# A change to a kernel

A Trainium2 kernel in raw Bass. Each change is traced through the code before it is run; then its result is given, and at the end why.

## The inputs

The reference program's inputs, by name, type and shape:

~~~text
L0_attn_x: float32 [2, 1024, 512]
L0_attn_Wq: float32 [512, 512]
L0_attn_Wk: float32 [512, 512]
L0_attn_Wv: float32 [512, 512]
L0_attn_Wg: float32 [512, 512]
L0_attn_Wo: float32 [512, 512]
L0_attn_gamma: float32 [512]
L0_attn_beta: float32 [512]
L0_ffn_base_w: float32 [512, 512]
L0_ffn_base_b: float32 [512]
L0_ffn_router_w: float32 [8, 512]
L0_ffn_router_b: float32 [8]
L0_ffn_lora_A: float32 [8, 512, 16]
L0_ffn_lora_B: float32 [8, 16, 512]
L1_attn_Wq: float32 [512, 512]
L1_attn_Wk: float32 [512, 512]
L1_attn_Wv: float32 [512, 512]
L1_attn_Wo: float32 [512, 512]
L1_attn_Wbeta: float32 [512, 16]
L1_attn_ln_w: float32 [16, 32]
L1_attn_ln_b: float32 [16, 32]
L1_attn_Wg1: float32 [512, 32]
L1_attn_Wg2: float32 [32, 512]
L1_attn_norm_w: float32 [512]
L1_ffn_gate_weight: float32 [16, 512]
L1_ffn_e_score_correction_bias: float32 [16]
L1_ffn_gate_proj: float32 [16, 352, 512]
L1_ffn_up_proj: float32 [16, 352, 512]
L1_ffn_down_proj: float32 [16, 512, 352]
L1_ffn_shared_gate_w: float32 [704, 512]
L1_ffn_shared_up_w: float32 [704, 512]
L1_ffn_shared_down_w: float32 [512, 704]
~~~

## The kernel

This version passes the check below. Parts that the changes do not touch are left out, as marked.

~~~python
from contextlib import ExitStack
import numpy as np
import concourse.bass as bass
from concourse import mybir
ALU = mybir.AluOpType
ACT = mybir.ActivationFunctionType
F32 = mybir.dt.float32
F32R = mybir.dt.float32r
U32 = mybir.dt.uint32
AX = mybir.AxisListType.X
P = 128
B, L, D, H = 2, 1024, 512, 16
DH = D // H
KC = D // P
NT = L // P
HG = P // DH
# ... lines 17 to 20 left out
TTT = 16
NCH = P // TTT
# ... lines 23 to 39 left out
class Phase:
# ... lines 41 to 48 left out
    def sb(self, name, shape, dt=F32):
        return self.stack.enter_context(self.nc.sbuf_tensor(f"{self.name}_{name}", shape, dt))
    def sb2(self, name, shape, dt=F32):
        return [self.sb(f"{name}{b}", shape, dt) for b in range(2)]
# ... lines 53 to 56 left out
        self.nc.clear_and_free_semaphores([s.sem for s in self.counters])
# ... lines 58 to 63 left out
        last = pe.matmul(out, hi(c), wlo(c), start=False, stop=stop and c == n - 1, skip_group_check=True)
# ... lines 65 to 100 left out
        self.eps = eps
# ... lines 102 to 138 left out
        self.nc, self.eps = nc, eps
# ... lines 140 to 160 left out
def gated_recurrence(nc, K, bank, a):
# ... lines 162 to 168 left out
    ph = Phase(nc, "gla")
# ... lines 170 to 198 left out
    with nc.Block() as block:
# ... lines 200 to 254 left out
        def _(act):
# ... lines 256 to 279 left out
            def values(n):
                act.wait_ge(s["v"], n + 1)
                if n >= 2:
                    act.wait_ge(s["y"], n - 1)
                nc.scalar.copy(V[n % 2][:], PJ[1][:]).then_inc(s["V"], 1)
# ... lines 285 to 349 left out
        def _(dve):
# ... lines 351 to 395 left out
            def masked(n):
                dve.wait_ge(s["A"], n + 1)
                if n:
                    dve.wait_ge(s["y"], n)
                for j in MASKS:
                    nc.vector.tensor_tensor(Am[:, j], BK[j][:, 0:KC * SUB].rearrange(chunks, c=KC),
                                            causal[:].unsqueeze(1).to_broadcast([P, KC, SUB]), ALU.mult).then_inc(s["Am"], 1)
# ... lines 403 to 450 left out
        def _(pe):
            def project(n, m):
                name, made = (("Wg", "z"), ("Wv", "v"), ("Wq", "q"), ("Wk", "k"))[m]
# ... lines 454 to 573 left out
def lora_and_projections(nc, K, bank, a):
# ... lines 575 to 582 left out
    ph = Phase(nc, "ffn")
    LOADS = 4
# ... lines 585 to 597 left out
    q3, kn, sq, sg = ph.sb2("q3", [P, D]), ph.sb2("kn", [P, D]), ph.sb2("sq", [P, D]), ph.sb2("sg", [P, D])
    qe, one = ph.sb2("qe", [P, D]), ph.sb("one", [P, 1])
    kw = ph.sb2("kw", [P, 6, H])
    te = ph.sb2("te", [P, HG, KC, DH + 1])
# ... lines 602 to 604 left out
    kk, own = ph.sb2("kk", [P, D]), ph.sb("own", [P, HG])
# ... lines 606 to 620 left out
    consts = ph.counter("consts", 16 * 8)
# ... lines 622 to 626 left out
    with nc.Block() as block:
        def rows(name, i, b):
            return a[name][bass.ds((i * 2 + (b - 2)) * P, P), :]
        def place(b, i):
            n = 2 * i - 1 - b
            return n % LOADS, n // LOADS + 1
# ... lines 633 to 653 left out
                sp.wait_ge(s["kk"][b].sem, s["kk"][b].now(i))
# ... lines 655 to 660 left out
                sp.dma_start(rows("te", i, b), te[b][:].rearrange("p j g d -> p (j g d)")).then_inc(s["te_out"][b].sem, 16)
# ... lines 662 to 677 left out
        def _(pool):
# ... lines 679 to 686 left out
            def rates(b, i):
                pool.wait_ge(s["eta"][b].sem, s["eta"][b].now(i))
                sig = kw[b][:, 5].rearrange("p (g j) -> p g j", g=KC)
                pool.wait_ge(s["te_out"][b].sem, s["te_out"][b].last(i))
                nc.gpsimd.tensor_tensor(te[b][:, :, :, DH].rearrange("p j g -> p g j"), sig, sig,
                                        ALU.add).then_inc(s["eta2"][b].sem, 1)
            def goals(b, i):
                pool.wait_ge(s["te"][b].sem, s["te"][b].now(i))
# ... lines 695 to 712 left out
        def _(act):
# ... lines 714 to 730 left out
            def features_and_rates(b, i):
                act.wait_ge(s["bg"][b].sem, s["bg"][b].now(i))
                nc.scalar.copy(g1[b][:], bk[b][1][:, H:H + DH]).then_inc(s["g1"][b].sem, 1)
                act.wait_ge(s["eta2"][b].sem, s["eta2"][b].last(i))
                nc.scalar.activation(kw[b][:, 5], bk[b][1][:, 0:H], ACT.Exp, scale=-1.0).then_inc(s["eta_e"][b].sem, 1)
            def keys_squared(b, i):
                act.wait_ge(s["k"][b].sem, s["k"][b].now(i))
                nc.scalar.activation(sq[b][:], bk[b][3][:], ACT.Square).then_inc(s["sq"][b].sem, 1)
            def keys_root(b, i):
# ... lines 740 to 742 left out
                nc.scalar.activation(kw[b][:, 2], kw[b][:, 1], ACT.Exp, scale=-0.5).then_inc(s["kn3"][b].sem, 1)
            def sigmoid(b, i, dst, src, e, log, made):
                nc.scalar.activation(dst[:], src, ACT.Exp, scale=-1.0).then_inc(s[e][b].sem, 1)
                act.wait_ge(s[e][b].sem, s[e][b].now(i))
                nc.scalar.activation(dst[:], dst[:], ACT.Ln, bias=one[:, 0:1]).then_inc(s[log][b].sem, 1)
                act.wait_ge(s[log][b].sem, s[log][b].now(i))
                nc.scalar.activation(dst[:], dst[:], ACT.Exp, scale=-1.0).then_inc(s[made][b].sem, 1)
# ... lines 750 to 753 left out
            def gate_features(b, i):
                act.wait_ge(s["g1Tp"][b].sem, s["g1Tp"][b].now(i))
                nc.scalar.copy(g1T[b][:], bk[b][1][0:DH, FULL_RATE:FULL_RATE + P]).then_inc(s["g1T"][b].sem, 1)
            def keys_turned(b, i):
# ... lines 758 to 761 left out
                nc.scalar.copy(kk[b][:].rearrange("p (j g d) -> p g j d", j=HG, d=DH), by_chunk(kn[b][:])).then_inc(s["kk"][b].sem, 1)
# ... lines 763 to 797 left out
        def _(dve):
            dve.wait_ge(consts.sem, consts.now(1))
            def trail_x1(b, i):
                dve.wait_ge(s["x1h"][b].sem, s["x1h"][b].now(i))
                nc.vector.tensor_tensor(x1l[b][:].rearrange("p c t -> p (c t)"), bk[b][3][:],
                                        x1h[b][:].bitcast(F32).rearrange("p c t -> p (c t)"), ALU.subtract).then_inc(s["x1l"][b].sem, 1)
# ... lines 804 to 806 left out
            def route(b, i):
# ... lines 808 to 818 left out
                links.step(dve, nc.vector.tensor_reduce(tot[b][:, 0:1], ex[b][:], AX, ALU.add))
                links.step(dve, nc.vector.reciprocal(tot[b][:, 1:2], tot[b][:, 0:1]))
                links.step(dve, nc.vector.tensor_scalar(ex[b][:], ex[b][:], tot[b][:, 1:2], 2.0, ALU.mult, ALU.mult))
                nc.vector.tensor_tensor(mid[b][:].rearrange("p (e r) -> p e r", e=EXPERTS),
                                        bk[b][1][:, 0:P].rearrange("p (e r) -> p e r", e=EXPERTS),
                                        ex[b][:].unsqueeze(2).to_broadcast([P, EXPERTS, RANK]), ALU.mult).then_inc(s["mid"][b].sem, 1)
            def trail_mid(b, i):
                dve.wait_ge(s["mh"][b].sem, s["mh"][b].now(i))
                nc.vector.tensor_tensor(ml[b][:], bk[b][3][:, 0:P], mh[b][:].bitcast(F32), ALU.subtract).then_inc(s["ml"][b].sem, 1)
# ... lines 828 to 836 left out
            def trail_x2(b, i):
                dve.wait_ge(s["x2h"][b].sem, s["x2h"][b].now(i))
                nc.vector.tensor_tensor(xl[b][:].rearrange("p c t -> p (c t)"), bk[b][0][:],
                                        xh[b][:].bitcast(F32).rearrange("p c t -> p (c t)"), ALU.subtract).then_inc(s["x2l"][b].sem, 1)
            def keys(b, i):
                dve.wait_ge(s["sq"][b].sem, s["sq"][b].now(i))
                links.step(dve, nc.vector.tensor_reduce(kw[b][:, 0], heads_of(sq[b][:]), AX, ALU.add))
                nc.vector.tensor_scalar(kw[b][:, 0], kw[b][:, 0], 1e-6, None, ALU.add).then_inc(s["kn1"][b].sem, 1)
                dve.wait_ge(s["kn3"][b].sem, s["kn3"][b].now(i))
                links.step(dve, nc.vector.tensor_tensor(kw[b][:, 3], kw[b][:, 2], kw[b][:, 2], ALU.mult))
                links.step(dve, nc.vector.tensor_tensor(kw[b][:, 3], kw[b][:, 3], kw[b][:, 0], ALU.mult))
                links.step(dve, nc.vector.tensor_scalar(kw[b][:, 3], kw[b][:, 3], -0.5, 1.5, ALU.mult, ALU.add))
                links.step(dve, nc.vector.tensor_tensor(kw[b][:, 4], kw[b][:, 3], kw[b][:, 2], ALU.mult))
                dve.wait_ge(s["kk"][b].sem, s["kk"][b].last(i))
                step("kn", b, i, nc.vector.tensor_tensor(heads_of(kn[b][:]), heads_of(bk[b][3][:]),
                                                      kw[b][:, 4].unsqueeze(2).to_broadcast([P, H, DH]), ALU.mult))
            def gates(b, i):
                dve.wait_ge(s["eta_e"][b].sem, s["eta_e"][b].now(i))
                links.step(dve, nc.vector.tensor_scalar(kw[b][:, 5], kw[b][:, 5], 1.0, None, ALU.add))
                nc.vector.reciprocal(kw[b][:, 5], kw[b][:, 5]).then_inc(s["eta"][b].sem, 1)
            def queries(b, i):
                dve.wait_ge(s["qe"][b].sem, s["qe"][b].now(i))
                dve.wait_ge(s["stored"][b].sem, s["stored"][b].last(i))
                nc.vector.tensor_tensor(q3[b][:], bk[b][2][:], qe[b][:], ALU.mult).then_inc(s["q3"][b].sem, 1)
            def targets(b, i):
# ... lines 862 to 864 left out
                nc.vector.tensor_tensor(te[b][:, :, :, 0:DH].rearrange("p j g d -> p g j d"), by_chunk(bk[b][0][:]),
                                        by_chunk(kn[b][:]), ALU.subtract).then_inc(s["te"][b].sem, 1)
            def means(b, i):
                dve.wait_ge(s["tw"][b].sem, s["tw"][b].now(i))
                links.step(dve, nc.vector.tensor_reduce(tm[b][:].rearrange("p j g -> p (j g)"), te[b][:, :, :, 0:DH].rearrange("p j g d -> p (j g) d"), AX, ALU.add))
# ... lines 870 to 872 left out
            for front, back, before in ORDER:
# ... lines 874 to 883 left out
                if back:
                    keys(*back)
# ... lines 886 to 889 left out
                if back:
                    if back[1] < NT:
                        trail_x1(back[0], back[1] + 1)
                    queries(*back)
        @block.tensor
        def _(pe):
            pe.wait_ge(consts.sem, consts.now(1))
            def turn(b, i, src, dst, got, made):
                pe.wait_ge(s[got][b].sem, s[got][b].now(i))
                turned(b, src, dst, made)
            def turned(b, src, dst, made):
                for c in range(KC):
                    last = pe.transpose(dst[:, c * P:(c + 1) * P], src[:, c * P:(c + 1) * P], ident[:])
                last.then_inc(s[made][b].sem, 1)
# ... lines 904 to 912 left out
            def rates(b, i):
                pe.wait_ge(s["x1l"][b].sem, s["x1l"][b].now(i))
                pe.wait_ge(s["kT"][b].sem, s["kT"][b].last(i))
                times(bk[b][1][:, 0:FULL_RATE], x1h[b], x1l[b], "AR").then_inc(s["lm"][b].sem, 1)
# ... lines 917 to 937 left out
            def gate_out(b, i):
                pe.wait_ge(s["te"][b].sem, s["te"][b].now(i))
# ... lines 940 to 942 left out
            for front, back, before in ORDER:
                if front:
                    rates(*front)
# ... lines 946 to 948 left out
                    b, i = before
                    gate_out(b, i)
                    turn(b, i, q3[b], bk[b][2], "q3", "qTp")
                if back:
                    gates_and_keys(*back)
                if front:
                    lora_lead(*front)
                    base(*front)
                if back:
                    turn_gate(*back)
                if front:
                    lora(*front)
                if back:
                    b, i = back
                    times(bk[b][2][:], xh[b], xl[b], "Wq3").then_inc(s["q"][b].sem, 1)
                    if i < NT:
                        turn_x1(b, i + 1)
                    turn_keys(b, i)
                    times(bk[b][0][:], xh[b], xl[b], "Wv3").then_inc(s["v"][b].sem, 1)
    nc.clear_and_free_semaphores([links.sem])
    ph.end()
    top.close()
def ttt_recurrence(nc, K, bank, a):
# ... lines 972 to 980 stand in the diff
    zero = ph.sb("zero", [P, 2 * P])
    KQ = ph.sb2("KQ", [P, 2, B, ST, G, R64])
    kk = ph.sb2("kk", [P, ST, G, HG, DH])
    te = ph.sb2("te", [P, ST, G, DH + 1])
# ... lines 985 to 995 stand in the diff
        return n // ST % 2, n % ST
    def keys(n, g, b):
        f, r = place(n)
        return KQ[f][:, 0, b, r, g]
# ... lines 1000 to 1005 stand in the diff
        @block.sync
        def _(sp):
            for t, src in ((tri, K["tri"]), (seq, K["seq"]), (w_row, a["ln_w"])):
                sp.dma_start(t[:] if len(t.shape) < 3 else t[:].rearrange("p g d -> p (g d)"), src).then_inc(s["consts"], 16)
# ... lines 1010 to 1025 stand in the diff
                    for j in range(HG):
                        r = slice(b * R64 + j * TTT, b * R64 + (j + 1) * TTT)
# ... lines 1028 to 1034 stand in the diff
                        r = slice(b * R64 + j * TTT, b * R64 + (j + 1) * TTT)
                        sp.dma_start(dst[j], qh[i % 2][r].rearrange("t n g e -> t n (g e)")).then_inc(qh_out[i % 2], 16)
            load(0)
            load(1)
            for i in range(NI):
                store(i)
                if i + 2 < NI:
                    load(i + 2)
            for f in range(2):
                sp.wait_ge(qh_out[f], 16 * 8 * NI // 2)
        @block.gpsimd
        def _(pool):
            nc.gpsimd.memset(zero[:], 0.0).then_inc(s["zero"], 1)
            nc.gpsimd.memset(kk[0][:], 0.0).then_inc(cleared[0], 1)
            nc.gpsimd.memset(kk[1][:], 0.0).then_inc(cleared[1], 1)
# ... lines 1050 to 1085 stand in the diff
            dve.wait_ge(s["consts"], 16 * 3)
# ... lines 1087 to 1201 stand in the diff
    ph = Phase(nc, "out")
    wf, wh, wl = ph.sb("w_raw", [P, KC, D]), ph.sb("w_hi", [P, KC, D], F32R), ph.sb("w_lo", [P, KC, D], F32R)
    tb, ob, xb = bank[0:2], bank[2:5], bank[5:7]
    ident, norm_w = ph.sb("ident", [P, P]), ph.sb("norm_w", [P, KC])
    w_all, b_all = ph.sb("w_all", [P, D]), ph.sb("b_all", [P, D])
    eps6, eps5 = ph.sb("eps6", [P, 1]), ph.sb("eps5", [P, 1])
    LOADS = 4
    qh, q3, sg, x2 = ([ph.sb(f"{n}{k}", [P, D]) for k in range(LOADS)] for n in ("qh", "q3", "sg", "x2"))
    sq, so, xc, wg, qg = (ph.sb2(n, [P, D]) for n in ("sq", "so", "xc", "wg", "qg"))
    og = [ph.sb(f"og{k}", [P, D]) for k in range(3)]
    oh, ol = ph.sb2("oh", [P, KC, P], F32R), ph.sb2("ol", [P, KC, P], F32R)
    w = ph.sb2("w", [P, 6, H])
    st, mv = ph.sb2("st", [P, 6]), ph.sb2("mv", [P, 6])
    s = {n: nc.alloc_semaphore(name=f"out_{n}") for n in
         ("consts", "w_in", "wh", "wl", "eps", "wg", "qb", "qg", "sq", "s2", "sd", "rs", "t1", "t2", "og", "so", "s3", "sd2", "rs2", "o5", "oT",
          "oh", "ol", "o", "st", "mv", "sd3", "rs3", "nm", "x3", "x3T", "xh", "xl")}
    rows_in, x2_in = ([nc.alloc_semaphore(name=f"out_{n}{k}") for k in range(LOADS)] for n in ("rows_in", "x2_in"))
    stored = nc.alloc_semaphore(name="out_stored")
    def rows(name, n):
        return a[name][n * P:(n + 1) * P, :]
    def by_place(v):
        return v.rearrange("p (g j e) -> p j g e", g=KC, j=HG)
    def placed(v):
        return v.rearrange("p (j g e) -> p j g e", g=KC, j=HG)
    def each_head(v):
        return v.unsqueeze(2).to_broadcast([P, H, DH])
    with nc.Block() as block:
        @block.sync
        def _(sp):
            def load(n):
                if n >= LOADS:
                    sp.wait_ge(s["og"], n - LOADS + 1)
                for t, name in ((qh, "qh"), (sg, "sg"), (q3, "q3")):
# ... lines 1235 to 1240 left out
            for dst, src in ((w_all, a["w_all"]), (b_all, a["b_all"]), (norm_w, a["norm_w"]), (ident, K["ident"])):
                sp.dma_start(dst[:], src).then_inc(s["consts"], 16)
# ... lines 1243 to 1257 left out
        def _(pool):
            nc.gpsimd.memset(eps6[:], 1e-6).then_inc(s["eps"], 1)
            nc.gpsimd.memset(eps5[:], 1e-5).then_inc(s["eps"], 1)
            pool.wait_ge(s["consts"], 16 * 4)
# ... lines 1262 to 1270 left out
        def _(act):
            nc.scalar.preload_act_table_set("sqrt_and_others")
            def square(n):
                act.wait_ge(rows_in[n % LOADS], 48 * (n // LOADS + 1))
                if n >= 2:
                    act.wait_ge(s["s2"], n - 1)
                nc.scalar.activation(sq[n % 2][:], qh[n % LOADS][:], ACT.Square).then_inc(s["sq"], 1)
            def root(n, col, got, made):
                act.wait_ge(s[got], n + 1)
                nc.scalar.activation(w[n % 2][:, col + 1], w[n % 2][:, col], ACT.Sqrt, scale=1.0 / DH, bias=eps6[:, 0:1]).then_inc(s[made], 1)
            def square_out(n):
# ... lines 1282 to 1284 left out
                nc.scalar.activation(so[n % 2][:], og[n % 3][:], ACT.Square).then_inc(s["so"], 1)
            def lead(n):
# ... lines 1287 to 1289 left out
                nc.scalar.copy(oh[n % 2][:].rearrange("p c t -> p (c t)"), tb[n % 2][:]).then_inc(s["oh"], 1)
            def root_x(n):
                act.wait_ge(s["mv"], n + 1)
                nc.scalar.activation(mv[n % 2][:, 2:3], mv[n % 2][:, 1:2], ACT.Sqrt, bias=eps5[:, 0:1]).then_inc(s["sd3"], 1)
            def normed(n):
                act.wait_ge(s["nm"], n + 1)
                nc.scalar.activation(acc[:, n], ob[n % 3][:], ACT.Identity, scale=mv[n % 2][:, 3:4], bias=mv[n % 2][:, 4:5]).then_inc(s["x3"], 1)
            def column_lead(n):
                act.wait_ge(s["x3T"], n + 1)
                nc.scalar.copy(xh[:, :, n * P:(n + 1) * P], xb[n % 2][:].rearrange("p (c t) -> p c t", c=KC)).then_inc(s["xh"], 1)
            act.wait_ge(s["eps"], 2)
            square(0)
            square(1)
            root(0, 1, "s2", "sd")
            act.wait_ge(s["w_in"], 16)
            act.wait_ge(s["consts"], 16 * 4)
            for c in range(KC):
                nc.scalar.activation(wh[:, c], wf[:, c], ACT.Copy, scale=norm_w[:, c:c + 1]).then_inc(s["wh"], 1)
            square_out(0)
            root(0, 3, "s3", "sd2")
            for n in range(N + 2):
                if n >= 2:
                    normed(n - 2)
                if n + 1 < N:
                    root(n + 1, 1, "s2", "sd")
# ... lines 1315 to 1327 left out
        def _(dve):
# ... lines 1329 to 1331 left out
            def summed(n):
                dve.wait_ge(s["sq"], n + 1)
                nc.vector.tensor_reduce(w[n % 2][:, 1], heads_of(sq[n % 2][:]), AX, ALU.add).then_inc(s["s2"], 1)
            def gated(n):
                x = xc[n % 2]
                dve.wait_ge(s["sd"], n + 1)
                step("rs", n, nc.vector.reciprocal(w[n % 2][:, 0], w[n % 2][:, 2]))
                dve.wait_ge(rows_in[n % LOADS], 48 * (n // LOADS + 1))
                step("t1", n, nc.vector.tensor_tensor(heads_of(x[:]), heads_of(qh[n % LOADS][:]), each_head(w[n % 2][:, 0]), ALU.mult))
# ... lines 1341 to 1346 left out
            def summed_out(n):
                dve.wait_ge(s["so"], n + 1)
                nc.vector.tensor_reduce(w[n % 2][:, 3], heads_of(so[n % 2][:]), AX, ALU.add).then_inc(s["s3"], 1)
            def unit(n):
                dve.wait_ge(s["sd2"], n + 1)
                step("rs2", n, nc.vector.reciprocal(w[n % 2][:, 5], w[n % 2][:, 4]))
                nc.vector.tensor_tensor(heads_of(og[n % 3][:]), heads_of(og[n % 3][:]), each_head(w[n % 2][:, 5]), ALU.mult).then_inc(s["o5"], 1)
            def trail(n):
# ... lines 1355 to 1357 left out
                nc.vector.tensor_tensor(ol[n % 2][:].rearrange("p c t -> p (c t)"), tb[n % 2][:],
                                        oh[n % 2][:].bitcast(F32).rearrange("p c t -> p (c t)"), ALU.subtract).then_inc(s["ol"], 1)
# ... lines 1360 to 1365 left out
            def shift(n):
                dve.wait_ge(s["sd3"], n + 1)
                step("rs3", n, nc.vector.reciprocal(mv[n % 2][:, 3:4], mv[n % 2][:, 2:3]))
                nc.vector.tensor_scalar(mv[n % 2][:, 4:5], mv[n % 2][:, 0:1], mv[n % 2][:, 3:4], -1.0, ALU.mult, ALU.mult).then_inc(s["nm"], 1)
            def column_trail(n):
                dve.wait_ge(s["xh"], n + 1)
                nc.vector.tensor_tensor(xl[:, :, n * P:(n + 1) * P], xb[n % 2][:].rearrange("p (c t) -> p c t", c=KC),
                                        xh[:, :, n * P:(n + 1) * P].bitcast(F32), ALU.subtract).then_inc(s["xl"], 1)
            summed(0)
            gated(0)
            dve.wait_ge(s["consts"], 16 * 4)
            dve.wait_ge(s["w_in"], 16)
            for c in range(KC):
                dve.wait_ge(s["wh"], c + 1)
                nc.vector.scalar_tensor_tensor(wl[:, c], wf[:, c], norm_w[:, c:c + 1], wh[:, c].bitcast(F32), ALU.mult, ALU.subtract).then_inc(s["wl"], 1)
# ... lines 1381 to 1400 left out
        def _(pe):
            pe.wait_ge(s["consts"], 16 * 4)
            for n in range(N + 2):
# ... lines 1404 to 1417 left out
                if n < N:
# ... lines 1419 to 1421 left out
                    pe.matmul(ob[n % 3][:], ident[:], x2[n % LOADS][:], start=True, stop=False, skip_group_check=True)
# ... lines 1423 to 1427 left out
    nc.clear_and_free_semaphores([*s.values(), *rows_in, *x2_in, stored])
    nc.all_engine_barrier()
    ph.stack.close()
class Routing:
    def __init__(self, nc, ph, dve, bank, w6, slot6, expert_row):
        N = B * NT
        self.nc, self.dve, self.bank, self.w6, self.slot6, self.expert_row = nc, dve, bank, w6, slot6, expert_row
        self.bias = ph.sb("bias", [P, MOE_E])
# ... lines 1436 to 1440 left out
        self.c1, self.c2 = ph.sb("c1", [P, N, MOE_E, MOE_E]), ph.sb("c2", [P, N // 2, MOE_E, MOE_E])
# ... lines 1442 to 1446 left out
        self.scored, self.chain, self.chosen, self.counted, self.counts_read, self.placed = (
            nc.alloc_semaphore(name=f"route_{n}") for n in ("scored", "chain", "chosen", "counted", "counts_read", "placed"))
# ... lines 1449 to 1474 left out
    def larger(self, vals, m):
        half = B * NT // 2
# ... lines 1477 to 1520 left out
        earlier = self.view(self.c2, B * NT, MOE_E)
# ... lines 1522 to 1562 left out
def shared_experts(nc, K, bank, a, acc, w6, slot6, x_row, y_row, expert_row, xh, xl):
    N, NB = B * NT, 4
    TB = N * P // NB
    ph = Phase(nc, "moe")
    GU, DN = 2 * KC * MOE_I, 3 * D
# ... lines 1568 to 1572 left out
    before, ones = ph.sb("before", [P, P]), ph.sb("ones", [P, P])
# ... lines 1574 to 1578 left out
    gate_in, consts, freed, lead, trail, logits_made, logits_out, logits_turned, given, listed, turned, rows_made = (
        nc.alloc_semaphore(name=f"slots_{n}") for n in
# ... lines 1581 to 1750 left out
def routed_experts(nc, K, bank, a, x_row, y_row, expert_row):
    ph = Phase(nc, "routed")
    GU, DN, NR = 2 * KC * MOE_I, 3 * D, (MOE_E + NS) * P
# ... lines 1754 to 1760 left out
    zero, ident = ph.sb("zero", [P, DN]), ph.sb("ident", [P, P])
# ... lines 1762 to 1767 left out
    asked, consts, zeroed = (nc.alloc_semaphore(name=f"routed_{n}") for n in ("asked", "consts", "zeroed"))
# ... lines 1769 to 1929 left out
def last_stage(nc, a, acc, w6):
    N = B * NT
    ph = Phase(nc, "last")
    y = [ph.sb(f"y{k}", [P, TOP, D]) for k in range(4)]
    st, mv, rs, eps = ph.sb("st", [P, N, 6]), ph.sb("mv", [P, N, 2]), ph.sb("rs", [P, 2, N]), ph.sb("eps", [P, 1])
    less = ph.sb("less", [P, N])
    added, stats, aggr, root, negated, centred, inv, done, stored = (
        nc.alloc_semaphore(name=f"last_{n}") for n in ("added", "stats", "aggr", "root", "negated", "centred", "inv", "done", "stored"))
    y_in = [nc.alloc_semaphore(name=f"last_y_in{k}") for k in range(4)]
    with nc.Block() as block:
# ... lines 1940 to 1947 left out
        def _(dve):
            nc.vector.memset(eps[:], 1e-5)
            def inverse(m):
                dve.wait_ge(root, 2 * m + 2)
                nc.vector.reciprocal(rs[:, 1, 2 * m:2 * m + 2], rs[:, 0, 2 * m:2 * m + 2]).then_inc(inv, 1)
# ... lines 1953 to 2069 left out
def build(nc, a, out):
# ... lines 2071 to 2074 left out
    a["kk"] = nc.dram_tensor("mid_kk", (B * NT * HG * TTT, NCH * P), F32).ap()
# ... lines 2076 to 2078 left out
    with ExitStack() as ctx:
        bank = [ctx.enter_context(nc.psum_tensor(f"bank{k}", [P, D], F32)) for k in range(8)]
# ... lines 2081 to 2109 left out
~~~

## The check

Each version is built for the chip and then run in the instruction-level simulator with its race detector on. The run must end, and the outputs must be finite and agree with the reference within bounds. A version can fail by a data race, a semaphore race, a deadlock, NaN or inf, wrong values, a read of memory that it has not written, or a refusal by the build. The simulator fills memory that was never written with NaN and refuses most reads of bytes that still belong to an earlier tile.

## Change 1, to the kernel above

~~~diff
--- before.py
+++ after.py
@@ -972,9 +972,10 @@
     ST, NI = NCH, NT
     STEPS, HALF = ST * NI, ST // 2
     ph = Phase(nc, "ttt")
-    bS, bQ, bA, bC = bank[0:4]
-    bH = bank[4:6]
-    G = KC
+    HALVES, G = 2, KC
+    GH = G // HALVES
+    bS, bQ, bH = bank[0:2], bank[2:4], bank[4:6]
+    bA, bC = bank[6:8]
     R64 = HG * TTT
     tri, seq = ph.sb("tri", [P, R64]), ph.sb("seq", [P, 2])
     w_row, w2 = ph.sb("w_row", [P, G, DH]), ph.sb("w2", [P, G, DH])
@@ -985,11 +986,13 @@
     qh = ph.sb2("qh", [P, ST, G, DH])
     S = ph.sb("S", [P, G, B, DH])
     am, cross = ph.sb("am", [P, G, R64]), ph.sb("cross", [P, G, R64])
-    u, ub = ph.sb("u", [P, G, DH]), ph.sb("ub", [P, G, B, DH])
-    c1, c2, c3, c4, c5, c6 = (ph.sb(f"c{k}", [P, G, DH]) for k in range(6))
-    eps, m, re = ph.sb("eps", [P, 1]), ph.sb("m", [P, 6, G]), ph.sb("re", [P, G])
-    s = {n: nc.alloc_semaphore(name=f"ttt_{n}") for n in (
-        "consts", "zero", "eps", "w2", "s0", "S", "KH", "KS", "QS", "A", "KK", "cross", "sq", "s2", "sd", "xw", "r1", "v1", "rs", "re",
+    u, ub = ph.sb2("u", [P, G, DH]), ph.sb2("ub", [P, G, B, DH])
+    sq, xw, v1, t, hat, gw, p, q, v2 = (ph.sb(f"{k}", [P, G, DH]) for k in ("sq", "xw", "v1", "t", "hat", "gw", "p", "q", "v2"))
+    eps = ph.sb("eps", [P, 1])
+    s2, sd, rs, r1, r2, re = (ph.sb(k, [P, HALVES, GH]) for k in ("s2", "sd", "rs", "r1", "r2", "re"))
+    s = {n: nc.alloc_semaphore(name=f"ttt_{n}") for n in ("consts", "zero", "eps", "w2", "s0")}
+    done = {n: [nc.alloc_semaphore(name=f"ttt_{n}{h}") for h in range(HALVES)] for n in (
+        "S", "KH", "KS", "QS", "A", "KK", "cross", "sq", "s2", "sd", "xw", "r1", "v1", "rs", "re",
         "t", "hat", "gw", "p", "r2", "q", "v2", "u", "ub", "am", "SU", "AU", "qh")}
     cleared, in_KQ, in_te, qh_out = ([nc.alloc_semaphore(name=f"ttt_{n}{f}") for f in range(2)] for n in ("cleared", "in_KQ", "in_te", "qh_out"))
     def place(n):
@@ -1000,6 +1003,8 @@
     def queries(n, g, b):
         f, r = place(n)
         return KQ[f][:, 1, b, r, g]
+    def heads(h):
+        return slice(h * GH, (h + 1) * GH)
     def rows(name, i):
         return a[name][i * B * P:(i + 1) * B * P, :]
     with nc.Block() as block:
@@ -1010,16 +1015,18 @@
             def load(i):
                 f = i % 2
                 if i >= 2:
-                    sp.wait_ge(s["QS"], ST * (i - 1))
-                    sp.wait_ge(s["KK"], ST * (i - 1))
+                    for h in range(HALVES):
+                        sp.wait_ge(done["QS"][h], ST * (i - 1))
+                        sp.wait_ge(done["KK"][h], ST * (i - 1))
                 for k, name in enumerate(("ks", "qs")):
                     for b in range(B):
                         dst = KQ[f][:, k, b].rearrange("p n g t -> p (n g t)")
                         sp.dma_start(dst, rows(name, i)[b * P:(b + 1) * P, :]).then_inc(in_KQ[f], 16)
                 sp.wait_ge(cleared[f], 1)
                 if i >= 2:
-                    sp.wait_ge(s["u"], ST * (i - 1))
-                    sp.wait_ge(s["SU"], ST * (i - 1))
+                    for h in range(HALVES):
+                        sp.wait_ge(done["u"][h], ST * (i - 1))
+                        sp.wait_ge(done["SU"][h], ST * (i - 1))
                 for b in range(B):
                     keys_src = a["kk"][(i * B + b) * R64:(i * B + b + 1) * R64, :].rearrange("(j t) (n d) -> j t n d", j=HG, d=DH)
                     goal_src = rows("te", i)[b * P:(b + 1) * P, :].rearrange("(n t) (j e) -> j t n e", t=TTT, j=HG)
@@ -1028,7 +1035,8 @@
                         sp.dma_start(te[f][r].rearrange("t n g e -> t n (g e)"), goal_src[j]).then_inc(in_te[f], 16)
                         sp.dma_start(kk[f][r, :, :, j].rearrange("t n g d -> t (n g) d"), keys_src[j]).then_inc(in_te[f], 16)
             def store(i):
-                sp.wait_ge(s["qh"], ST * (i + 1))
+                for h in range(HALVES):
+                    sp.wait_ge(done["qh"][h], ST * (i + 1))
                 for b in range(B):
                     dst = rows("qh", i)[b * P:(b + 1) * P, :].rearrange("(n t) (j e) -> j t n e", t=TTT, j=HG)
                     for j in range(HG):
@@ -1050,36 +1058,41 @@
         @block.scalar
         def _(act):
             nc.scalar.preload_act_table_set("sqrt_and_others")
-            def deviation(n):
-                act.wait_ge(s["KH"], n + 1)
-                if n:
-                    act.wait_ge(s["r2"], n)
-                nc.scalar.activation(c2[:].rearrange("p g e -> p (g e)"), bH[n % 2][:, 0:P], ACT.Square).then_inc(s["sq"], 1)
-                act.wait_ge(s["s2"], n + 1)
-                nc.scalar.activation(m[:, 2], m[:, 1], ACT.Sqrt, scale=1.0 / DH, bias=eps[:, 0:1]).then_inc(s["sd"], 1)
-            def state(n):
-                act.wait_ge(s["SU"], n)
-                if n:
-                    act.wait_ge(s["QS"], n)
-                    act.wait_ge(s["KS"], n + 1)
+            def deviation(n, h):
+                act.wait_ge(done["KH"][h], n + 1)
+                nc.scalar.activation(sq[:, heads(h)].rearrange("p g e -> p (g e)"), bH[h][:, 0:GH * DH], ACT.Square).then_inc(done["sq"][h], 1)
+                act.wait_ge(done["s2"][h], n + 1)
+                nc.scalar.activation(sd[:, h], s2[:, h], ACT.Sqrt, scale=1.0 / DH, bias=eps[:, 0:1]).then_inc(done["sd"][h], 1)
+            def state(n, h):
+                if n:
+                    act.wait_ge(done["SU"][h], n)
                 else:
-                    act.wait_ge(s["s0"], 1)
-                nc.scalar.copy(S[:].rearrange("p g b e -> p (g b e)"), bS[:, 0:2 * P]).then_inc(s["S"], 1)
-            state(0)
-            act.wait_ge(s["eps"], 1)
-            deviation(0)
-            for n in range(STEPS):
+                    act.wait_ge(s["s0"], HALVES)
+                nc.scalar.copy(S[:, heads(h)].rearrange("p g b e -> p (g b e)"), bS[h][:, 0:GH * B * DH]).then_inc(done["S"][h], 1)
+            def result(n, h):
                 f, r = place(n)
-                if n + 1 < STEPS:
-                    act.wait_ge(s["KK"], n + 1)
-                    act.wait_ge(s["KH"], n + 1)
-                    nc.scalar.copy(cross[:].rearrange("p g n -> p (g n)"), bC[:, 0:G * R64]).then_inc(s["cross"], 1)
-                    deviation(n + 1)
-                    state(n + 1)
-                act.wait_ge(s["AU"], n + 1)
+                act.wait_ge(done["AU"][h], n + 1)
                 if r == 0 and n >= 2 * ST:
                     act.wait_ge(qh_out[f], 16 * 8 * (n // (2 * ST)))
-                nc.scalar.copy(qh[f][:, r].rearrange("p g e -> p (g e)"), bQ[:, 0:P]).then_inc(s["qh"], 1)
+                nc.scalar.copy(qh[f][:, r, heads(h)].rearrange("p g e -> p (g e)"), bQ[h][:, 0:GH * DH]).then_inc(done["qh"][h], 1)
+            def next_keys(n, h):
+                act.wait_ge(done["KK"][h], n + 1)
+                nc.scalar.copy(cross[:, heads(h)].rearrange("p g n -> p (g n)"),
+                               bC[:, h * GH * R64:(h + 1) * GH * R64]).then_inc(done["cross"][h], 1)
+            for h in range(HALVES):
+                state(0, h)
+            act.wait_ge(s["eps"], 1)
+            for h in range(HALVES):
+                deviation(0, h)
+                next_keys(0, h)
+            for n in range(STEPS):
+                for h in range(HALVES):
+                    if n + 1 < STEPS:
+                        deviation(n + 1, h)
+                        state(n + 1, h)
+                    result(n, h)
+                    if n + 2 < STEPS:
+                        next_keys(n + 1, h)
         @block.vector
         def _(dve):
             nc.vector.memset(eps[:], 1e-6).then_inc(s["eps"], 1)
@@ -1087,115 +1100,179 @@
             nc.vector.tensor_tensor(w2[:], w_row[:], w_row[:], ALU.mult).then_inc(s["w2"], 1)
             dve.wait_ge(s["w2"], 1)
             def over_e(t):
-                return t.unsqueeze(2).to_broadcast([P, G, DH])
-            for n in range(STEPS):
+                return t.unsqueeze(2).to_broadcast([P, GH, DH])
+            def kh(h):
+                return bH[h][:, 0:GH * DH].rearrange("p (g e) -> p g e", g=GH)
+            def squares_summed(n, h):
+                dve.wait_ge(done["sq"][h], n + 1)
+                nc.vector.tensor_reduce(s2[:, h], sq[:, heads(h)], AX, ALU.add).then_inc(done["s2"][h], 1)
+            def weighted(n, h):
+                nc.vector.tensor_tensor(xw[:, heads(h)], kh(h), w2[:, heads(h)], ALU.mult).then_inc(done["xw"][h], 1)
+            def weighted_summed(n, h):
+                dve.wait_ge(done["xw"][h], n + 1)
+                nc.vector.tensor_reduce(r1[:, h], xw[:, heads(h)], AX, ALU.add).then_inc(done["r1"][h], 1)
+            def weighted_centred(n, h):
+                dve.wait_ge(done["r1"][h], n + 1)
+                nc.vector.scalar_tensor_tensor(v1[:, heads(h)], over_e(r1[:, h]), -1.0 / DH, xw[:, heads(h)], ALU.mult, ALU.add).then_inc(done["v1"][h], 1)
+            def inverse(n, h):
+                dve.wait_ge(done["sd"][h], n + 1)
+                nc.vector.reciprocal(rs[:, h], sd[:, h]).then_inc(done["rs"][h], 1)
+            def keys_normed(n, h):
+                dve.wait_ge(done["rs"][h], n + 1)
+                nc.vector.tensor_tensor(hat[:, heads(h)], kh(h), over_e(rs[:, h]), ALU.mult).then_inc(done["hat"][h], 1)
+            def weighted_normed(n, h):
+                dve.wait_ge(done["v1"][h], n + 1)
+                nc.vector.tensor_tensor(t[:, heads(h)], v1[:, heads(h)], over_e(rs[:, h]), ALU.mult).then_inc(done["t"][h], 1)
+            def to_goal(n, h):
                 f, r = place(n)
-                kh = bH[n % 2][:, 0:P].rearrange("p (g e) -> p g e", g=G)
-                dve.wait_ge(s["sq"], n + 1)
-                nc.vector.tensor_reduce(m[:, 1], c2[:], AX, ALU.add).then_inc(s["s2"], 1)
-                nc.vector.tensor_tensor(c3[:], kh, w2[:], ALU.mult).then_inc(s["xw"], 1)
-                dve.wait_ge(s["xw"], n + 1)
-                nc.vector.tensor_reduce(m[:, 4], c3[:], AX, ALU.add).then_inc(s["r1"], 1)
-                dve.wait_ge(s["r1"], n + 1)
-                nc.vector.scalar_tensor_tensor(c4[:], over_e(m[:, 4]), -1.0 / DH, c3[:], ALU.mult, ALU.add).then_inc(s["v1"], 1)
-                dve.wait_ge(s["sd"], n + 1)
-                nc.vector.reciprocal(m[:, 3], m[:, 2]).then_inc(s["rs"], 1)
-                dve.wait_ge(s["v1"], n + 1)
-                dve.wait_ge(s["rs"], n + 1)
-                nc.vector.tensor_tensor(c3[:], c4[:], over_e(m[:, 3]), ALU.mult).then_inc(s["t"], 1)
-                nc.vector.tensor_tensor(c1[:], kh, over_e(m[:, 3]), ALU.mult).then_inc(s["hat"], 1)
                 if r == 0:
                     dve.wait_ge(in_te[f], 16 * 16 * (n // (2 * ST) + 1))
-                dve.wait_ge(s["t"], n + 1)
-                nc.vector.tensor_tensor(c3[:], c3[:], te[f][:, r, :, 0:DH], ALU.add).then_inc(s["gw"], 1)
-                nc.vector.tensor_tensor(re[:], m[:, 3], te[f][:, r, :, DH], ALU.mult).then_inc(s["re"], 1)
-                dve.wait_ge(s["hat"], n + 1)
-                dve.wait_ge(s["gw"], n + 1)
-                nc.vector.tensor_tensor(c2[:], c3[:], c1[:], ALU.mult).then_inc(s["p"], 1)
-                dve.wait_ge(s["p"], n + 1)
-                nc.vector.tensor_reduce(m[:, 5], c2[:], AX, ALU.add).then_inc(s["r2"], 1)
-                dve.wait_ge(s["r2"], n + 1)
-                nc.vector.tensor_tensor(c5[:], c1[:], over_e(m[:, 5]), ALU.mult).then_inc(s["q"], 1)
-                dve.wait_ge(s["q"], n + 1)
-                nc.vector.scalar_tensor_tensor(c6[:], c5[:], 1.0 / DH, c3[:], ALU.mult, ALU.subtract).then_inc(s["v2"], 1)
-                if n:
-                    dve.wait_ge(s["SU"], n)
-                    dve.wait_ge(s["AU"], n)
-                dve.wait_ge(s["re"], n + 1)
-                dve.wait_ge(s["v2"], n + 1)
-                nc.vector.tensor_tensor(u[:], c6[:], over_e(re[:]), ALU.mult).then_inc(s["u"], 1)
-                dve.wait_ge(s["u"], n + 1)
-                if n + 1 < STEPS:
-                    nc.vector.tensor_tensor(ub[:], u[:].unsqueeze(2).to_broadcast([P, G, B, DH]),
-                                            seq[:].unsqueeze(1).unsqueeze(3).to_broadcast([P, G, B, DH]), ALU.mult).then_inc(s["ub"], 1)
-                dve.wait_ge(s["A"], n + 1)
-                nc.vector.tensor_tensor(am[:], bA[:, 0:G * R64].rearrange("p (g n) -> p g n", g=G),
-                                        tri[:].unsqueeze(1).to_broadcast([P, G, R64]), ALU.mult).then_inc(s["am"], 1)
+                dve.wait_ge(done["t"][h], n + 1)
+                nc.vector.tensor_tensor(gw[:, heads(h)], t[:, heads(h)], te[f][:, r, heads(h), 0:DH], ALU.add).then_inc(done["gw"][h], 1)
+            def rates(n, h):
+                f, r = place(n)
+                nc.vector.tensor_tensor(re[:, h], rs[:, h], te[f][:, r, heads(h), DH], ALU.mult).then_inc(done["re"][h], 1)
+            def along_keys(n, h):
+                dve.wait_ge(done["gw"][h], n + 1)
+                nc.vector.tensor_tensor(p[:, heads(h)], gw[:, heads(h)], hat[:, heads(h)], ALU.mult).then_inc(done["p"][h], 1)
+            def along_summed(n, h):
+                dve.wait_ge(done["p"][h], n + 1)
+                nc.vector.tensor_reduce(r2[:, h], p[:, heads(h)], AX, ALU.add).then_inc(done["r2"][h], 1)
+            def projected(n, h):
+                dve.wait_ge(done["r2"][h], n + 1)
+                nc.vector.tensor_tensor(q[:, heads(h)], hat[:, heads(h)], over_e(r2[:, h]), ALU.mult).then_inc(done["q"][h], 1)
+            def taken_off(n, h):
+                dve.wait_ge(done["q"][h], n + 1)
+                nc.vector.scalar_tensor_tensor(v2[:, heads(h)], q[:, heads(h)], 1.0 / DH, gw[:, heads(h)], ALU.mult, ALU.subtract).then_inc(done["v2"][h], 1)
+            def update(n, h):
+                dve.wait_ge(done["v2"][h], n + 1)
+                nc.vector.tensor_tensor(u[n % 2][:, heads(h)], v2[:, heads(h)], over_e(re[:, h]), ALU.mult).then_inc(done["u"][h], 1)
+            def by_sequence(n, h):
+                dve.wait_ge(done["u"][h], n + 1)
+                nc.vector.tensor_tensor(ub[n % 2][:, heads(h)], u[n % 2][:, heads(h)].unsqueeze(2).to_broadcast([P, GH, B, DH]),
+                                        seq[:].unsqueeze(1).unsqueeze(3).to_broadcast([P, GH, B, DH]), ALU.mult).then_inc(done["ub"][h], 1)
+            def masked(n, h):
+                dve.wait_ge(done["A"][h], n + 1)
+                nc.vector.tensor_tensor(am[:, heads(h)], bA[:, h * GH * R64:(h + 1) * GH * R64].rearrange("p (g n) -> p g n", g=GH),
+                                        tri[:].unsqueeze(1).to_broadcast([P, GH, R64]), ALU.mult).then_inc(done["am"][h], 1)
+            def first_of(n, h):
+                squares_summed(n, h)
+                weighted(n, h)
+                weighted_summed(n, h)
+                inverse(n, h)
+                weighted_centred(n, h)
+                keys_normed(n, h)
+                weighted_normed(n, h)
+            def both(n, h, m, k):
+                if (n or h) and n + h < STEPS:
+                    by_sequence(n - 1 + h, 1 - h)
+                to_goal(n, h)
+                rates(n, h)
+                along_keys(n, h)
+                masked(n, h)
+                along_summed(n, h)
+                if m < STEPS:
+                    squares_summed(m, k)
+                projected(n, h)
+                if m < STEPS:
+                    weighted(m, k)
+                taken_off(n, h)
+                if m < STEPS:
+                    weighted_summed(m, k)
+                update(n, h)
+                if m < STEPS:
+                    weighted_centred(m, k)
+                    inverse(m, k)
+                    keys_normed(m, k)
+                    weighted_normed(m, k)
+            first_of(0, 0)
+            for n in range(STEPS):
+                both(n, 0, n, 1)
+                both(n, 1, n + 1, 0)
         @block.tensor
         def _(pe):
             def half(b):
                 return slice(b * R64, (b + 1) * R64)
-            def keys_times_state(n):
-                for g in range(G):
+            def of(h):
+                return range(h * GH, (h + 1) * GH)
+            def column(g, width):
+                return slice(g % GH * width, (g % GH + 1) * width)
+            def keys_times_state(n, h):
+                pe.wait_ge(done["S"][h], max(n, 1))
+                if n:
+                    pe.wait_ge(done["hat"][h], n)
+                for g in of(h):
                     for b in range(B):
-                        last = pe.matmul(bH[n % 2][half(b), g * DH:(g + 1) * DH], keys(n, g, b), S[:, g, b, :],
-                                         start=(g == 0), stop=False, skip_group_check=True)
-                return last
-            def queries_times_state(n):
-                for g in range(G):
+                        last = pe.matmul(bH[h][half(b), column(g, DH)], keys(n, g, b), S[:, g, b, :],
+                                         start=(g == h * GH), stop=False, skip_group_check=True)
+                last.then_inc(done["KS"][h], 1)
+            def queries_times_state(n, h):
+                if n:
+                    pe.wait_ge(done["qh"][h], n)
+                for g in of(h):
                     for b in range(B):
-                        last = pe.matmul(bQ[half(b), g * DH:(g + 1) * DH], queries(n, g, b), S[:, g, b, :],
-                                         start=(g == 0), stop=False, skip_group_check=True)
-                last.then_inc(s["QS"], 1)
-            def keys_times(out, n, other, made):
-                for g in range(G):
+                        last = pe.matmul(bQ[h][half(b), column(g, DH)], queries(n, g, b), S[:, g, b, :],
+                                         start=(g == h * GH), stop=False, skip_group_check=True)
+                last.then_inc(done["QS"][h], 1)
+            def keys_times(out, n, h, other, made):
+                for g in of(h):
                     for b in range(B):
                         last = pe.matmul(out[half(b), g * R64:(g + 1) * R64], keys(n, g, b), other(g, b),
                                          start=True, stop=True, skip_group_check=True)
-                last.then_inc(s[made], 1)
-            def prepare(n):
-                keys_times(bA, n, lambda g, b: queries(n, g, b), "A")
+                last.then_inc(done[made][h], 1)
+            def prepare(n, h):
                 if n + 1 < STEPS:
                     if place(n + 1)[1] == 0:
                         pe.wait_ge(in_KQ[place(n + 1)[0]], 16 * 4 * ((n + 1) // (2 * ST) + 1))
-                    keys_times(bC, n, lambda g, b: keys(n + 1, g, b), "KK")
+                    keys_times(bC, n, h, lambda g, b: keys(n + 1, g, b), "KK")
+                keys_times(bA, n, h, lambda g, b: queries(n, g, b), "A")
+            def keys_corrected(n, h):
+                pe.wait_ge(done["cross"][h], n)
+                for g in of(h):
+                    for b in range(B):
+                        last = pe.matmul(bH[h][half(b), column(g, DH)], cross[half(b), g, :], u[(n - 1) % 2][half(b), g, :],
+                                         start=False, stop=True, skip_group_check=True)
+                last.then_inc(done["KH"][h], 1)
+            def state_updated(n, h):
+                f, r = place(n)
+                pe.wait_ge(done["ub"][h], n + 1)
+                for g in of(h):
+                    last = pe.matmul(bS[h][:, column(g, B * DH)], kk[f][:, r, g].rearrange("p j d -> p (j d)"),
+                                     ub[n % 2][:, g].rearrange("p b e -> p (b e)"), start=False, stop=False, skip_group_check=True)
+                last.then_inc(done["SU"][h], 1)
+            def queries_corrected(n, h):
+                pe.wait_ge(done["am"][h], n + 1)
+                for g in of(h):
+                    for b in range(B):
+                        last = pe.matmul(bQ[h][half(b), column(g, DH)], am[half(b), g, :], u[n % 2][half(b), g, :],
+                                         start=False, stop=(g == (h + 1) * GH - 1), skip_group_check=True)
+                last.then_inc(done["AU"][h], 1)
             pe.wait_ge(s["zero"], 1)
-            pe.matmul(bS[:, 0:2 * P], zero[:, 0:P], zero[:], start=True, stop=False, skip_group_check=True).then_inc(s["s0"], 1)
+            for h in range(HALVES):
+                pe.matmul(bS[h][:, 0:GH * B * DH], zero[:, 0:P], zero[:, 0:GH * B * DH], start=True, stop=False,
+                          skip_group_check=True).then_inc(s["s0"], 1)
             pe.wait_ge(in_KQ[0], 16 * 4)
-            pe.wait_ge(s["S"], 1)
-            keys_times_state(0).then_inc(s["KS"], 1)
-            pe.matmul(bH[0][:, 0:P], zero[:, 0:P], zero[:, 0:P], start=False, stop=True, skip_group_check=True).then_inc(s["KH"], 1)
-            prepare(0)
+            for h in range(HALVES):
+                keys_times_state(0, h)
+                pe.matmul(bH[h][:, 0:GH * DH], zero[:, 0:P], zero[:, 0:GH * DH], start=False, stop=True, skip_group_check=True).then_inc(done["KH"][h], 1)
+                prepare(0, h)
+            keys_times_state(1, 0)
+            queries_times_state(0, 0)
             for n in range(STEPS):
-                f, r = place(n)
-                pe.wait_ge(s["S"], n + 1)
-                if n + 1 < STEPS:
-                    keys_times_state(n + 1).then_inc(s["KS"], 1)
-                if n:
-                    pe.wait_ge(s["qh"], n)
-                queries_times_state(n)
-                pe.wait_ge(s["u"], n + 1)
-                if n + 1 < STEPS:
-                    pe.wait_ge(s["cross"], n + 1)
-                    for g in range(G):
-                        for b in range(B):
-                            last = pe.matmul(bH[(n + 1) % 2][half(b), g * DH:(g + 1) * DH], cross[half(b), g, :], u[half(b), g, :],
-                                             start=False, stop=True, skip_group_check=True)
-                    last.then_inc(s["KH"], 1)
-                    pe.wait_ge(s["ub"], n + 1)
-                    for g in range(G):
-                        last = pe.matmul(bS[:, g * B * DH:(g + 1) * B * DH], kk[f][:, r, g].rearrange("p j d -> p (j d)"),
-                                         ub[:, g].rearrange("p b e -> p (b e)"), start=False, stop=False, skip_group_check=True)
-                    last.then_inc(s["SU"], 1)
-                pe.wait_ge(s["am"], n + 1)
-                for g in range(G):
-                    for b in range(B):
-                        last = pe.matmul(bQ[half(b), g * DH:(g + 1) * DH], am[half(b), g, :], u[half(b), g, :],
-                                         start=False, stop=(g == G - 1), skip_group_check=True)
-                last.then_inc(s["AU"], 1)
-                if n + 1 < STEPS:
-                    prepare(n + 1)
-    nc.clear_and_free_semaphores([*s.values(), *cleared, *in_KQ, *in_te, *qh_out])
+                for h in range(HALVES):
+                    pe.wait_ge(done["u"][h], n + 1)
+                    if n + 1 < STEPS:
+                        keys_corrected(n + 1, h)
+                        state_updated(n, h)
+                    queries_corrected(n, h)
+                    if n + 1 < STEPS:
+                        prepare(n + 1, h)
+                    m, k = n + h, 1 - h
+                    if m + 1 < STEPS:
+                        keys_times_state(m + 1, k)
+                    if m < STEPS:
+                        queries_times_state(m, k)
+    nc.clear_and_free_semaphores([*s.values(), *(x for v in done.values() for x in v), *cleared, *in_KQ, *in_te, *qh_out])
     ph.end()
 def attention_output(nc, K, bank, a, acc, xh, xl):
     N = B * NT
~~~

### Trace

1. The hunks, in order.
 - Banks: bS, bQ and bH become pairs (banks 0-1, 2-3, 4-5). bA is bank 6 and bC is bank 7, one bank each for both halves. HALVES=2, GH=2.
 - Buffers: u and ub get two copies by step parity. c1..c6 and m are replaced by sq, xw, v1, t, hat, gw, p, q, v2 and by s2, sd, rs, r1, r2, re of [P,2,2]. Semaphores `done[name][h]` are added.
 - `heads(h)` slices the chunk axis.
 - SP: load and store wait on both halves.
 - ACT: deviation, state, result and next_keys run per half.
 - DVE: `both(n,h,m,k)` mixes half h of step n with the start of half k of step m.
 - PE: per-half functions; prepare does KK before A; keys_times_state runs ahead.

2. Numbers: DH=32, G=4, HG=4, R64=64, ST=8, NI=8, STEPS=64. The semaphores number 5 + 28*2 + 8 = 69. "ttt_S0" and "ttt_s0" differ by case. `zero[:, 0:128]` lies within 256 columns. The buffers grow little.

3. Do the waits terminate? At the start, PE does keys_times_state(0,h), KH and prepare(0,h) for both halves, then keys_times_state(1,0), which needs S[0]>=1 and hat[0]>=1. `first_of(0, 0)` gives hat from sq, sd and KH. ACT's `next_keys(0,0)` needs KK[0]>=1, which prepare(0,0) gives before that point. In a middle trip, PE at (n,0) waits u[0]>=n+1 from both(n,0), whose tail needs sd[1]>=n+1. That comes from KH[1]>=n+1 at PE (n-1,1). ub[0]>=n+1 comes from by_sequence(n,0), first in both(n,1). ACT result(n,0) needs AU[0], which precedes prepare(n+1,0). At the last trip m=64 skips the look-ahead, and both(63,1) skips by_sequence. KK and cross stop at 63. No cycle appears.

4. Does S hold the right state? keys_times_state(n+1,h) waits `max(n, 1)` of its argument, so S[h]>=n+1, state n. state(n+1,h) waits SU[h]>=n+1. On PE, state_updated(n,0) follows keys(n+1,0) and queries(n,0), issued at (n-1,1); for half 1 they were issued at (n,0). Matmuls complete in program order, so the overwrite is ordered. At n=63 queries_times_state has no S wait, but `act` issues state(63,h) before result(62,h), and `pe.wait_ge(done["qh"][h], n)` requires that result. Closed by ACT's FIFO order.

5. The re wait was removed: can update read re early? rates increments `done["re"]`, which nothing waits on. along_keys, masked, along_summed, projected and taken_off follow it, and update waits v2. VectorE is a strict FIFO, and v2 belongs to a later instruction than re. The hat read in along_keys is likewise behind gw, which waited t, issued after hat.

6. Are u, ub and am reused too early? update(n,h) writes u[n%2], last read by queries_corrected(n-2,h) and keys_corrected(n-1,h). masked(n,h) precedes update and waits A[h]>=n+1; that increment lies in prepare(n,h), after queries_corrected(n-1,h). The same wait covers ub and am.

7. bH has one bank per half now. keys_times_state(n,h) waits hat[h]>=n, and keys_normed(n-1,h) follows the weighted read of the same half, whose xw was waited. The Square was waited through sq. bS[h] is rewritten after keys(n+2,h) has waited S[h]>=n+2. bQ waits qh. These hold.

8. Loads: KK now precedes A, so does KK>=8(i-1) still cover A's reads of KQ? QS[1]>=8(i-1) comes from queries(8i-9,1), issued at (8i-10,0), after both prepare(8i-9,h) calls. This is covered. te is covered by u and kk by SU.

9. bA: one bank for two halves. Half 0 uses columns 0..127, half 1 columns 128..255, all 128 partitions. Which line orders PE's write of one half against DVE's read of the other? PE at (n,0) runs prepare(n+1,0) after u[0]>=n+1, cross[0]>=n+1, ub[0]>=n+1 and am[0]>=n+1. DVE reads half 1 in masked(n,1), inside both(n,1), after by_sequence(n,0), to_goal, rates and along_keys. The ub[0] increment happens before those. So PE may write bank 6 columns 0..127 while DVE reads columns 128..255. With n=0: ub[0]=1 releases PE, and am[1]=1 is still to come. PE next waits am[1]>=1 only at (0,1). In the other direction A[1]>=n+1 was posted at (n-1,1), so masked(n,1) does not wait for the new write either.

10. bC has the same shape. ACT's next_keys(n,1) reads bank 7 columns 128..255 after deviation(n,1), state(n,1) and result(n-1,1). PE's prepare(n+1,0) writes columns 0..127 after cross[0]>=n+1. It reaches ACT's progress through ub[0], which implies sd[1]>=n+1 and so deviation(n,1), but not next_keys(n,1). cross[1]>=n+1 is waited only at (n,1). This pair is unordered too.

11. Do disjoint columns save it? By bytes the pairs do not overlap, and `start=True, stop=True` accumulates nothing, so clearing the other half's written-bits is harmless to values. But the Trainium skill's PSUM page says a TensorE write and a VectorE or ScalarE read in the same bank and 32-partition quadrant collide even at disjoint columns, and that guards must go by bank and quadrant. Both accesses span all quadrants. The removed code waited am for the whole bank, and cross for the whole bank, before prepare.

12. Weighing: values, deadlock and byte-level ordering hold throughout. The one fault is the unordered sharing of banks 6 and 7, met as early as n=0 on bA. A detector that judged only bytes would let it through, so some chance of passing remains. A report of a PSUM bank conflict is the forecast.

Verdict before the run: it fails with a data race (chance of passing: 42 in 100).

### Result

The version failed with a data race.

~~~text
PsumBankConflict: PSUM bank conflict (core 0): Activation READ(bank7) and the earlier PE WRITE(bank7) both use PSUM bank 7, partitions 0-31, and nothing orders them: the earlier instruction is PE instruction #6089 and engine Activation is only synchronized with PE instructions through #6079.
Prior Instruction I-17229 :  PE Matmult out=[dt.float32@bank7_set+128:[[512, 64], [1, 64]]] in=[dt.float32@ttt_KQ0_set+384:[[8192, 128], [1, 64]], dt.float32@ttt_KQ0_set+128:[[8192, 128], [1, 64]]] start_tensor_calc=True stop_tensor_calc=True tile_size=(128, 64) tile_position=(0, 0) 
Current Instruction I-12066 : ACT TensorCopy wait:S[ttt_KK0]>=1 out=[dt.float32@ttt_cross_set:[[256, 128], [1, 128]]] in=[dt.float32@bank7_set:[[512, 128], [1, 128]]]  update:S[ttt_cross0]++1
Prior Instruction Traceback:
  File
~~~

## Trying a fix

Steps 9 to 11 found the sharing of banks 6 and 7. Here `next_keys(0, 0)`, released by `ttt_KK0`>=1, reads bank7 while `prepare(0, 1)` writes bank7+128, half 1; only KK[0] orders them. Both banks need waits on the other half's reader.

~~~diff
--- before.py
+++ after.py
@@ -1225,5 +1225,9 @@
                     if place(n + 1)[1] == 0:
                         pe.wait_ge(in_KQ[place(n + 1)[0]], 16 * 4 * ((n + 1) // (2 * ST) + 1))
+                    if n or h:
+                        pe.wait_ge(done["cross"][1 - h], n + h)
                     keys_times(bC, n, h, lambda g, b: keys(n + 1, g, b), "KK")
+                if n or h:
+                    pe.wait_ge(done["am"][1 - h], n + h)
                 keys_times(bA, n, h, lambda g, b: queries(n, g, b), "A")
             def keys_corrected(n, h):
~~~

Each PE write of bank 7 or 6 now follows the other half's latest `cross` or `am` read, in both directions. The new risk is deadlock: `am[0]`>=n+1 before A(n, 1) needs only A[0], half 0's normalisation and earlier updates, all released before that wait. The cross wait stays inside `n + 1 < STEPS`, so its count never exceeds 63. A hidden fault elsewhere, such as the removed `re` wait, remains the main doubt. Chance of passing: 85 in 100.

The patched version passed the check.

The pass confirms that the waits end the reported conflict without deadlock; it was not run on a chip. They cure the fault but also hold back the PE work queued behind them, and the `am` wait was not tested alone. "only KK[0] orders them" is wrong: KK[0] orders PE's earlier matmuls before the read, not this write. "needs only A[0]" omits `in_te[f]`, which `to_goal` awaits when `r == 0`.

## Why change 1 failed

The deciding rule is in the message and on the Trainium skill's PSUM page: two engines on one bank and quadrant need ordering, disjoint columns included. Before the change one `KK` or `A` count followed all the writes of its bank and the reader waited for it, and one `cross` or `am` count covered all of its bank and PE waited for it before `prepare(n + 1)`; counts per half lost both, and the reported pair is of the first kind. By that page an overlap on a chip raises an error and spoils the read; not run.

The trace in hindsight. Step 11 decided it, on the sharing found in steps 9 and 10. Step 12's "met as early as n=0 on bA" misses the earliest pair: the reported one is on bC, before the loop. Steps 9 and 10 took only half 1's read against half 0's write; the report is the reverse, and the patched version waits both ways. Step 8 is false in "issued at (8i-10,0)": with `m, k = n + h, 1 - h`, queries(8i-9,1) is issued at (8i-9,0); its conclusion stands. The result settles step 12's doubt whether the detector judges bytes or banks, for two engines in PSUM: there it judges by bank and quadrant. The message does not name the pairs of steps 9 and 10; the patched version orders both.

To carry over. When work is split into halves that run out of step, check each PSUM bank both halves share, prologue included: one engine's access for one half must be ordered against another engine's access for the other half, reads and writes alike, wherever both touch the same bank and quadrant, whatever the columns.
